# A change to a kernel

A Trainium2 kernel in raw Bass. Each change is traced through the code before it is run; then its result is given, and at the end why.

## The inputs

From the reference program:

~~~python
kernel_name = 'mk_flamingo_gated_d1_seqx_r4_1a95cb'
~~~

The reference program's inputs, by name, type and shape:

~~~text
x: float32 [8, 100, 512]
ctx_1024: float32 [8, 361, 256]
mask_BxS2_bf1: bool [8, 361]
g_xattn: float32 [1]
g_ffn: float32 [1]
L0_xattn_Wq: float32 [512, 2048]
L0_xattn_Wk: float32 [256, 1024]
L0_xattn_Wv: float32 [256, 1024]
L0_xattn_Wo: float32 [2048, 512]
L0_ffn_w_ln1: float32 [512]
L0_ffn_wq: float32 [512, 512]
L0_ffn_bq: float32 [512]
L0_ffn_wk: float32 [512, 512]
L0_ffn_bk: float32 [512]
L0_ffn_wv: float32 [512, 512]
L0_ffn_bv: float32 [512]
L0_ffn_wo: float32 [512, 512]
L0_ffn_w_ln2: float32 [512]
L0_ffn_w_router: float32 [512, 8]
L0_ffn_w_gate_e: float32 [8, 512, 352]
L0_ffn_w_up_e: float32 [8, 512, 352]
L0_ffn_w_down_e: float32 [8, 352, 512]
L0_ffn_w_sh_gate: float32 [512, 1408]
L0_ffn_w_sh_up: float32 [512, 1408]
L0_ffn_w_sh_down: float32 [1408, 512]
L0_ffn_w_sh_eg: float32 [512, 1]
~~~

## The kernel

This version passes the check below. Parts that the changes do not touch are left out, as marked.

~~~python
from contextlib import ExitStack
from itertools import chain
import numpy as np
import concourse.bass as bass
from concourse import mybir
F = mybir.dt.float32
R = mybir.dt.float32r
BF = mybir.dt.bfloat16
U8 = mybir.dt.uint8
U32 = mybir.dt.uint32
I32 = mybir.dt.int32
ALU = mybir.AluOpType
ACT = mybir.ActivationFunctionType
AX = mybir.AxisListType.X
B, T, D = 8, 100, 512
# ... lines 16 to 19 left out
NE, EI = 8, 352
HB = 4
HT = HB * T
# ... lines 23 to 43 left out
class Region:
    def __init__(self, nc, start, end=SB_END):
        self.nc, self.at, self.end = nc, start, end
# ... lines 47 to 52 left out
    def ring(self, name, n, shape, dt=F):
        return [self.place(f"{name}{i}", shape, dt) for i in range(n)]
class Waiter:
    def __init__(self, eng):
        self.eng, self.met = eng, {}
    def wait_ge(self, semaphore, value):
        if self.met.get(id(semaphore), 0) < value:
            self.met[id(semaphore)] = value
            self.eng.wait_ge(semaphore, value)
# ... lines 62 to 103 left out
def norm_groups(half):
    out = []
    for i in range(HB + 2):
        out.append(([("x_stat", half, i)] if i < HB else []) + ([("x_norm", half, i - 1)] if 1 <= i <= HB else [])
                   + ([("x_turn", half, i - 2)] if i >= 2 else []))
    return out
def take(groups, n=None):
    part = groups[:n]
    del groups[:n]
    return [s for g in part for s in g]
def steps_mid():
# ... lines 115 to 117 left out
    yield from take(wo, 1)
    for _ in range(HB + 2):
        yield from take(nx, 1)
        yield from take(wo, 2)
    yield from take(wo)
    yield from take(nx)
    yield ("ctx", 4)
    q = [[("fetch_x",), ("q", 1, n)] for n in range(NH)]
    res = [[("resid", 0)]]
    for i in range(HB):
        res += [[("norm1", i)], [("square", i)] + ([("resid", i + 1)] if i + 1 < HB else [])]
    for _ in range(2 * HB):
        yield from take(q, 1)
        yield from take(res, 1)
    yield from take(res)
    yield ("ct", 4)
    yield ("ctx", 5)
    yield from take(q, 4)
    yield ("ct", 5)
# ... lines 137 to 145 stand in the diff
        return [first, second]
    hidden = [("hidden", j - 1, h)]
    return [first, second[:1] + hidden + second[1:]] if late else [first + hidden, second]
def down_groups(h):
    out = [[("fetch",), ("down", h, f, c)] for f in range(KD) for c in range(3)]
    out[0].insert(0, ("hidden", NJ - 1, h))
    return out
def steps_routed(s1):
    part = ("fetch_e",)
    between = [[("scale", b)] for b in range(B)] + [[("srow", 0, i)] for i in range(HB)]
    for i in range(NB + 1):
# ... lines 157 to 162 left out
        yield from take(s1, 1)
# ... lines 164 to 171 left out
        yield from take(between, 1)
    yield ("give", NB - 1)
def steps_ffn():
    fetch = ("fetch",)
# ... lines 176 to 178 left out
    yield from take(wo, 1)
    yield ("row", 0)
    for i in range(HB):
        yield from take(wo, 3)
        yield fetch
        yield ("turn", i)
        if i + 1 < HB:
            yield ("row", i + 1)
    yield from take(wo)
    yield ("ffn_constants",)
# ... lines 189 to 229 stand in the diff
    for n in (2, 1, 1, 1):
        yield from take(ep, 1)
        yield from take(s0, n)
    yield ("rank",)
    yield from take(s0, 4)
    for _ in range(AHEAD["e"]):
        yield ("fetch_e",)
    for b in range(B):
        yield ("rows", b)
        yield from take(s0, 1)
    yield from take(s0)
    s1 = [g for j in range(NJ) for g in up_groups(j, 1)] + down_groups(1)
    yield from take(s1, 4)
# ... lines 243 to 248 left out
    yield from take(s1, len(s1) - 3)
    for b in range(B):
        yield ("final", b)
    yield from take(s1)
    for i in range(HB):
        yield ("srow", 1, i)
def attention_jobs(half):
    b0, last = half * HB, half * HB + HB - 1
    steps = [(b, g) for b in range(b0, b0 + HB) for g in range(NKV)]
    out = [("k", b0, g) for g in range(3)]
    for i, (b, g) in enumerate(steps):
        if i + 3 < NS:
            out.append(("k", *steps[i + 3]))
        if b == b0 and g < 3:
            out.append(("v", b, 0, g))
        if 3 <= g <= 5:
            out.append(("v", b, 1, g - 3))
        if g == 1 and b > b0:
            out.append(("v", b, 0, 2))
        if b < last and g >= 6:
            out.append(("v", b + 1, 0, g - 6))
# ... lines 270 to 272 left out
class Plan:
    def __init__(self):
# ... lines 275 to 278 left out
        for jobs in self.jobs:
# ... lines 280 to 282 left out
            self.job_end.append(n)
# ... lines 284 to 287 left out
    def weights(self):
# ... lines 289 to 293 left out
        def signal(name, n=1):
            count[name] = count.get(name, 0) + n
# ... lines 296 to 298 left out
        for s in self.ffn:
            if s[0] == "qk":
                f.append(signal("pe_qk"))
            elif s[0] == "vrow":
                f.append(signal("pe_fv", HB))
            elif s[:2] == ("vbat", 0):
                f += [("pe_fv", 2 * 8 + HB)] * KD
            elif s[0] == "po":
                f.append(signal("pe_po"))
            elif s[0] in ("gate", "up", "down"):
                self.value[s] = signal({"gate": "pe_gate", "up": "pe_up", "down": "pe_d"}[s[0]])
                f.append(self.value[s])
# ... lines 311 to 315 left out
        e = [("pe_" + what, i + 1) for what, i, _ in e]
        self.unit_done = {"x": x, "f": f, "e": e}
        raws, at = [], {"x": 0, "f": 0}
# ... lines 319 to 346 left out
        for what, _, n in self.parts:
            self.part_hi.append(signal("act_e"))
            self.part_lo.append(signal("pool_e" if n == 0 and what != "ed" else "dve_e"))
    def banks(self):
        empty = {6: ("dve_pt", 4 * NS), 7: ("dve_o", 2 * NS)}
        self.bank, self.bank_free = {}, {}
        count, n, ring = {}, 0, [6, 7]
# ... lines 354 to 362 left out
        for s in self.ffn:
# ... lines 364 to 381 left out
            elif s[0] == "moe1":
                empty |= {0: ("act_fe", 32), 1: ("act_fe", 32), 2: ("act_fe", 32), 5: ("act_fe", 32), 3: ("act_ft", 16), 4: ("dve_cx", 8)}
                n, ring = 0, list(range(8))
# ... lines 385 to 410 left out
def flamingo_kernel(nc, x, ctx_in, mask, g_x, g_f, Wq, Wk, Wv, Wo, w_ln1, wq, b_q, wk, b_k, wv, b_v, wo,
# ... lines 412 to 416 left out
    def sem(name):
        if name not in handles:
            handles[name] = top.enter_context(nc.semaphore(name))
        return handles[name]
    banks = [top.enter_context(nc.psum_tensor(f"bank{i}", [128, 512], F)) for i in range(8)]
    P_ = Region(nc, SB_START)
# ... lines 423 to 432 left out
    ms = P_.place("ms", [T, B])
    mvz = P_.place("mvz", [T, B, 2])
    rz = P_.place("rz", [T, B])
# ... lines 436 to 443 left out
    eps2 = P_.place("eps2", [T, 1])
    raw = P_.ring("raw", 4, [128, 4, 128])
# ... lines 446 to 453 left out
    CTh = P_.ring("CTh", 2, [128, 2, SP], R)
    CTl = P_.ring("CTl", 2, [128, 2, SP], R)
    mb = P_.place("mb", [T, S])
    craw = P_.place("craw", [128, 3, C])
    ring = {"x": P_.ring("wx", 4, [128, 2, 4, 128], R)}
# ... lines 459 to 465 left out
    for i in range(2):
        PTh.append(A_.place(f"PTh{i}", [128, 3, 2 * T], R))
        PTl.append(A_.place(f"PTl{i}", [128, 3, 2 * T], R))
    SC = A_.ring("SC", 3, [T, 2, S])
    mx = A_.ring("mx", 3, [T, 4, 2])
# ... lines 471 to 473 left out
    X = C_.place("X", [T, HB, D])
    XTh = C_.place("XTh", [128, KD, HT], R)
    XTl = C_.place("XTl", [128, KD, HT], R)
    F_ = Region(nc, ffn0, work0)
    HTh = F_.ring("HTh", 2, [128, KD, HT], R)
    HTl = F_.ring("HTl", 2, [128, KD, HT], R)
    mid0 = F_.at
    QT, KT, V, CXh, CXl = ([None, None] for _ in range(5))
    PQ = []
    for h in range(2):
        QT[h] = F_.place(f"QT{h}", [128, KD, HT])
        KT[h] = F_.place(f"KT{h}", [128, KD, HT])
        V[h] = F_.place(f"V{h}", [T, HB, D])
        CXh[h] = F_.place(f"CXh{h}", [128, KD, HT], R)
        CXl[h] = F_.place(f"CXl{h}", [128, KD, HT], R)
        if h == 0:
            PQ = F_.ring("PQ", 2, [128, 3, HT])
            half1 = F_.at
    bvb = F_.place("bvb", [T, D])
    after1 = F_.at
    ln2b = F_.place("ln2b", [T, D])
    sm = F_.ring("sm", 4, [T, 4, 4])
    WR = F_.place("WR", [128, KD, 10])
# ... lines 497 to 510 left out
    before = F_.place("before", [T, T], BF)
# ... lines 512 to 528 left out
    E_ = Region(nc, work0 + 4 * (KD * HT + HB * D))
    ln1b = E_.place("ln1b", [T, D])
    HR = E_.ring("HR", 3, [T, XW])
    ring["f"] = E_.ring("wf", 6, [128, 2, 4, 128], R)
    y1 = E_.at
    PF = E_.ring("PF", 4, [T, 4, T])
    PTf = E_.ring("PTf", 6, [T, 4, T])
# ... lines 536 to 547 left out
    TM = D0.ring("TM", 2, [128, HT])
    yo = D0.ring("yo", 2, [128, D])
    Y = Region(nc, work0 + 4 * KD * HT + 992).place("Y", [128, KD, HT])
    ring["e"] = Region(nc, half1, after1).ring("we", 6, [128, 2, 2 * EI], R)
    Q_ = Region(nc, y1)
    eraw = Q_.ring("eraw", 6, [128, 2 * EI])
# ... lines 554 to 559 left out
    XB = S1.ring("XB", 2, [128, D])
    A2 = Region(nc, F_.at, work0 + 4 * KD * HT + 992)
    TE = A2.ring("TE", 2, [128, 3 * 128])
    ATh = A2.ring("ATh", 2, [128, 3, 128], R)
    ATl = A2.ring("ATl", 2, [128, 3, 128], R)
# ... lines 565 to 573 left out
    def by_batch(ap):
        return ap.rearrange("p (b t) -> p b t", t=T)
# ... lines 576 to 578 left out
        at = u % 32
# ... lines 580 to 584 left out
    for s in plan.ffn:
# ... lines 586 to 591 left out
        elif s[0] in ("gate", "up"):
            w, j = sh_gate if s[0] == "gate" else sh_up, s[1]
            f_uses.append([(lambda t: t[:, :, :], kpn(w)[:, :, j * 128:(j + 1) * 128])])
        elif s[0] == "down":
            _, h, f, c = s
            v = sh_down.rearrange("(j p) f -> p j f", p=128)[:, :, f * 128:(f + 1) * 128]
            a, n = ((0, 4), (4, 4), (8, 3))[c]
            f_uses.append([(lambda t, n=n: t[:, 0:n, :], v[:, a:a + n, :])])
# ... lines 600 to 608 left out
    def weights(stream, u):
        return ring[stream][u % SLOTS[stream]]
    def part_shape(u):
        what, _, n = plan.parts[u]
# ... lines 613 to 620 left out
    def sync_program(eng):
# ... lines 622 to 630 left out
        def fetch(stream):
# ... lines 632 to 640 left out
        def load_part():
# ... lines 642 to 655 left out
            if what == "ed":
                o, rows = EC[n]
                dst, src = eraw[u % 6][0:rows, 0:D], w_down[e, o:o + rows, :].rearrange("e p n -> (e p) n")
            else:
                dst = eraw[u % 6][:, :].rearrange("p (k n) -> p k n", k=2)
                src = expert_in[what][e, :, 2 * n:2 * n + 2, :].rearrange("e p k n -> (e p) k n")
            eng.dma_start(dst, src).then_inc(sem(f"dma_er{u % 6}"), 16)
# ... lines 663 to 675 left out
        def zero_rows():
# ... lines 677 to 679 left out
            for o in range(0, n, HB * D):
                w = min(HB * D, n - o)
                eng.dma_start(v[:, o:o + w], z[:, 0:w]).then_inc(sem("dma_zero"), 16)
            eng.dma_start(s_sum[TT:TT + 64, :], Z[0:64, HB, :]).then_inc(sem("dma_zero"), 16)
            eng.dma_start(s_sum[TT + 64:TROWS, :], Z[0:64, HB, :]).then_inc(sem("dma_zero"), 16)
        def rotate(h, n):
            at = 8 * h + n
            p = PQ[at % 2]
            sp.wait_ge(sem("act_f"), at + 1)
            for q in range(8):
                a, b = 16 * q, 16 * (q ^ 1)
                eng.dma_start(p[a:a + 16, 1, :], p[b:b + 16, 0, :]).then_inc(sem(f"dma_rot{at % 2}"), 16)
        for i in (1, 3):
            eng.dma_start(X[:, i, :], x[i]).then_inc(sem(f"dma_x{i}"), 16)
        for name, *a in steps_head():
            if name == "fetch_x":
                fetch("x")
            elif name == "kv":
                key_value_weights(*a)
        zero_rows()
        for _ in range(KD):
            fetch("x")
        for name, *a in steps_mid():
            if name == "fetch_x":
                fetch("x")
        for _ in range(KD):
            fetch("x")
        for name, *a in plan.ffn:
            if name == "fetch_x":
                fetch("x")
            elif name == "fetch":
                ahead = 3 if fetched["x"] == n_units["x"] else 1
# ... lines 712 to 718 stand in the diff
                    load_part()
                asked["e"] += 1
            elif name == "xload":
# ... lines 722 to 728 left out
    def scalar_program(eng):
        act = Waiter(eng)
        fetched = {"x": 0, "f": 0, "e": 0}
        def fetch(stream):
# ... lines 733 to 765 left out
        def x_root(half, i):
# ... lines 767 to 769 left out
            eng.activation(rs[:, b:b + 1], mv[:, b, 1:2], ACT.Sqrt, bias=eps1[:, 0:1]).then_inc(sem("act_root"), 1)
# ... lines 771 to 808 left out
        def attention(half):
            b0, last = half * HB, half * HB + HB - 1
# ... lines 811 to 818 left out
            def v_tile(b, hv, c):
                j, n = plan.job["v", b, hv, c], CH[c][1]
                act.wait_ge(sem("pe_j"), j)
                if b > b0:
# ... lines 823 to 837 left out
            for g in range(3):
                k_tile(b0, g)
            for i in range(NS + 3):
# ... lines 841 to 851 left out
                if live:
                    t = half * NS + i
                    act.wait_ge(sem("dve_nmx"), t + 1)
                    for h in range(2):
                        sc = SC[t % 3][:, h, :]
                        eng.activation(sc, sc, ACT.Exp, bias=mx[t % 3][:, 1, h:h + 1], scale=XS,
                                       accum_out=mx[t % 3][:, 2, h:h + 1]).then_inc(sem("act_exp"), 1)
                    if i + 3 < NS:
                        k_tile(*steps[i + 3])
                    if b == b0 and g < 3:
# ... lines 862 to 864 left out
                    if g == 1 and b > b0:
# ... lines 866 to 879 left out
                if i in WO_AT:
                    fetch("x")
# ... lines 882 to 891 left out
        def norm1(b):
            act.wait_ge(sem("dve_var1"), b + 1)
            eng.activation(rs[:, b:b + 1], mv[:, b, 1:2], ACT.Sqrt, bias=eps1[:, 0:1]).then_inc(sem("act_root1"), 1)
            act.wait_ge(sem("dve_x1"), b + 1)
            eng.dma_start(s_sum[b * T:(b + 1) * T, :], XR[:, b % HB, :]).then_inc(sem("dma_st1"), 16)
        def square(b):
            act.wait_ge(sem("dve_ms1"), b + 1)
            eng.activation(rz[:, b:b + 1], ms[:, b:b + 1], ACT.Sqrt, bias=eps2[:, 0:1]).then_inc(sem("act_rz"), 1)
        def turn(b):
            act.wait_ge(sem("pe_ht"), b + 1)
            src = banks[plan.bank["turn", b] if b >= HB else 4 + b % 2][:, 0:KD * T].rearrange("p (k t) -> p k t", k=KD)
# ... lines 903 to 907 left out
            act.wait_ge(sem("pool_const"), CONST["router"])
            eng.dma_start(WR[:, :, 0:NE], kpn(w_router)).then_inc(sem("dma_wr"), 16)
            eng.dma_start(WR[:, :, NE:NE + 1], kpn(sh_eg), allow_slow_non_contiguous=True).then_inc(sem("dma_wr"), 16)
        def qk(h, n):
            at = 8 * h + n
            act.wait_ge(sem("pe_qk"), at + 1)
            if at >= 2:
                act.wait_ge(sem("dve_rope"), at - 1)
            bank = banks[plan.bank["qk", h, n]]
            act.wait_ge(sem("pool_const"), CONST["causal"])
            bias, scale = (bkc, 1.0) if n % 2 else (bqn, -FS)
            eng.activation(PQ[at % 2][:, 0, :], bank[:, 0:HT], ACT.Identity, bias=bias[:, n // 2:n // 2 + 1],
                           scale=scale).then_inc(sem("act_f"), 1)
        def self_attention(n):
            u = n - 3
            if 0 <= u < 32 and u % 2 == 0:
                act.wait_ge(sem("pe_ft"), u + 1)
                if u >= 6:
# ... lines 926 to 933 left out
            if u < 32:
                act.wait_ge(sem("dve_fn"), u + 1)
                if u >= 4:
                    act.wait_ge(sem("pe_ft"), u - 3)
# ... lines 938 to 944 stand in the diff
            if h == 0:
                act.wait_ge(sem("pe_rows"), B)
# ... lines 947 to 956 stand in the diff
            eng.activation(H2h[h][:, :, batch_slice(i)], src, ACT.Copy).then_inc(sem("act_h2"), 1)
        def elog(h):
            act.wait_ge(sem("pe_r"), h + 1)
            eng.activation(LT[:, :], banks[plan.bank["elog", h]][0:10, 0:HT], ACT.Copy).then_inc(sem("act_lt"), 1)
        def esoft(h):
            act.wait_ge(sem("dve_pr"), h + 1)
            eng.activation(pr[:, :, :], pr[:, :, :], ACT.Exp).then_inc(sem("act_pe"), 1)
            eng.activation(L[:, :, NE:NE + 1], L[:, :, NE:NE + 1], ACT.Tanh, scale=0.5).then_inc(sem("act_sg"), 1)
        def gate(j, h):
# ... lines 966 to 973 left out
            else:
                e = eng.activation(TM[n % 2][:, :], bank[:, 0:HT], ACT.Tanh, scale=0.5)
# ... lines 976 to 1018 left out
        def expert_down(i):
# ... lines 1020 to 1023 left out
            eng.activation(yo[i % 2][:, :], banks[plan.bank["ed", i]][:, :], ACT.Copy,
                           scale=weight[:, i:i + 1]).then_inc(sem("act_ey"), 1)
        x_load(0)
        eng.dma_start(ident[:, :], c_id).then_inc(sem("dma_ident"), 16)
        for name, *a in steps_head():
# ... lines 1029 to 1032 left out
            elif name == "fetch_x":
                fetch("x")
# ... lines 1035 to 1072 left out
        for name, *a in plan.ffn:
# ... lines 1074 to 1109 left out
            elif name == "moe0":
                act.wait_ge(sem("pe_po"), KD)
                act.wait_ge(sem("dve_rope"), 16)
# ... lines 1113 to 1132 left out
    def vector_program(eng):
# ... lines 1134 to 1136 left out
        def chained(instruction):
            own[0] += 1
            instruction.then_inc(sem("dve_own"), 1)
            dve.wait_ge(sem("dve_own"), own[0])
# ... lines 1141 to 1144 left out
        def fetch(stream):
# ... lines 1146 to 1176 left out
        def x_norm(half, i):
# ... lines 1178 to 1180 left out
            eng.tensor_scalar(X[:, i, :], X[:, i, :], mv[:, b, 0:1], rs[:, b:b + 1], ALU.subtract,
                              ALU.mult).then_inc(sem("dve_norm"), 1)
# ... lines 1183 to 1195 left out
        def any_valid(b):
            dve.wait_ge(sem("dma_c"), 128)
            eng.tensor_reduce(anyv[:, b:b + 1], mask8[:, b * S:(b + 1) * S], AX, ALU.max).then_inc(sem("dve_any"), 1)
        def attention(half):
            b0, last = half * HB, half * HB + HB - 1
# ... lines 1201 to 1220 left out
            for g in range(3):
                k_tile(b0, g)
            for i in range(NS + 3):
                live = i < NS
                b, g = steps[i] if live else (None, None)
                if live:
                    t = half * NS + i
                    m = mx[t % 3]
                    if g == 0:
                        chained(eng.tensor_scalar(mb[:, :], mask8[:, b * S:(b + 1) * S], 1.0, BIG, ALU.subtract, ALU.mult))
# ... lines 1231 to 1233 left out
                    for h in range(2):
                        dve.wait_ge(sem("pe_s"), 2 * t + h + 1)
                        eng.tensor_tensor_reduce(SC[t % 3][:, h, :], banks[h][0:T, 0:S], mb[:, :], 1.0, -3.0e38, ALU.add,
                                                 ALU.max, m[:, 0, h:h + 1]).then_inc(sem("dve_s"), 1)
                    dve.wait_ge(sem("dve_s"), 2 * t + 2)
                    eng.tensor_scalar(m[:, 1, :], m[:, 0, :], -XS, None, ALU.mult).then_inc(sem("dve_nmx"), 1)
                if 1 <= i <= NS:
                    t = half * NS + i - 1
                    dve.wait_ge(sem("act_exp"), 2 * t + 2)
                    eng.reciprocal(mx[t % 3][:, 3, :], mx[t % 3][:, 2, :]).then_inc(sem("dve_rec"), 1)
# ... lines 1244 to 1250 left out
                if live:
                    if i + 3 < NS:
                        k_tile(*steps[i + 3])
                    if b == b0 and g < 3:
# ... lines 1255 to 1257 left out
                    if g == 1 and b > b0:
# ... lines 1259 to 1271 left out
        def resid(b):
# ... lines 1273 to 1277 left out
            bank = banks[plan.bank["resid", b] if b >= HB else 6 + i % 2]
            stt(XR[:, i, :], bank[0:T, :], tgx[:, 0:1], XR[:, i, :], ALU.mult, ALU.add).then_inc(sem("dve_x1"), 1)
            dve.wait_ge(sem("dve_x1"), b + 1)
            chained(eng.bn_stats(stat[:, b, :], XR[:, i, :]))
            eng.bn_aggr(mv[:, b, :], stat[:, b, :]).then_inc(sem("dve_var1"), 1)
        def norm1(b):
# ... lines 1284 to 1286 left out
            chained(eng.reciprocal(rs[:, b:b + 1], rs[:, b:b + 1]))
            eng.tensor_scalar(Z[:, b, :], XR[:, b % HB, :], mv[:, b, 0:1], rs[:, b:b + 1], ALU.subtract,
                              ALU.mult).then_inc(sem("dve_z"), 1)
            stt(ms[:, b:b + 1], mv[:, b, 1:2], rs[:, b:b + 1], rs[:, b:b + 1], ALU.mult, ALU.mult).then_inc(sem("dve_ms1"), 1)
        def row(b):
# ... lines 1292 to 1296 left out
            chained(eng.reciprocal(rz[:, b:b + 1], rz[:, b:b + 1]))
            stt(HR[b % 3][:, 0:D], Z[:, b, :], rz[:, b:b + 1], ln1b[:, :], ALU.mult, ALU.mult).then_inc(sem("dve_row"), 1)
        def turn(b):
            dve.wait_ge(sem("act_ht"), b + 1)
            src = banks[plan.bank["turn", b] if b >= HB else 4 + b % 2][:, 0:KD * T].rearrange("p (k t) -> p k t", k=KD)
            at = batch_slice(b)
            low(HTl[b // HB][:, :, at], src, HTh[b // HB][:, :, at]).then_inc(sem("dve_ht"), 1)
        def rope(h, n):
            at = 8 * h + n
            p = PQ[at % 2]
            dve.wait_ge(sem(f"dma_rot{at % 2}"), 128 * (at // 2 + 1))
            sin4 = sinT[:, :, :].broadcast_to([128, HB, T])
            chained(eng.tensor_tensor(by_batch(p[:, 1, :]), by_batch(p[:, 1, :]), sin4, ALU.mult))
            dve.wait_ge(sem("pool_cos"), at + 1)
            dst = KT[h] if n % 2 else QT[h]
            eng.tensor_tensor(dst[:, n // 2, :], p[:, 1, :], p[:, 2, :], ALU.add).then_inc(sem("dve_rope"), 1)
        def v_row(k):
            for i in range(HB):
                dve.wait_ge(sem("pe_fv"), HB * k + i + 1)
                dve.wait_ge(sem("dma_c2"), 32)
                eng.tensor_tensor(V[0][:, i, :], banks[i][0:T, :], bvb[:, :], ALU.add).then_inc(sem("dve_v"), 1)
        def v_add(i):
            dve.wait_ge(sem("pe_fv"), HB * KD + i + 1)
            eng.tensor_tensor(V[1][:, i, :], banks[plan.bank["vbat", i]][0:T, :], bvb[:, :], ALU.add).then_inc(sem("dve_v"), 1)
        def f_max(u):
# ... lines 1322 to 1326 left out
            eng.tensor_reduce(m[:, 1, :], src, AX, ALU.min).then_inc(sem("dve_fn"), 1)
        def self_attention(n):
# ... lines 1329 to 1341 left out
                dve.wait_ge(sem("act_cx"), u // 4 + 1)
                low(CXl[h][:, c, :], banks[4][:, 0:HT], CXh[h][:, c, :]).then_inc(sem("dve_cx"), 1)
            u = n - 1
# ... lines 1345 to 1350 stand in the diff
            dve.wait_ge(sem("pe_qk"), 8 * (h + 1))
            dve.wait_ge(sem("pe_fv"), HB * KD + HB * h)
            dve.wait_ge(sem("pe_er"), b + 1)
            eng.tensor_tensor(Z[:, b, :], banks[plan.bank["er", h, i]][0:T, :], Z[:, b, :], ALU.add).then_inc(sem("dve_x2"), 1)
            dve.wait_ge(sem("dve_x2"), b + 1)
# ... lines 1356 to 1369 stand in the diff
                dve.wait_ge(sem("pe_eh"), n - 3 - B + 1)
            stt(HR[n % 3][:, 0:D], Z[:, b, :], rz[:, b:b + 1], ln2b[:, :], ALU.mult, ALU.mult).then_inc(sem("dve_rms"), 1)
        def eh(h, i):
            dve.wait_ge(sem("act_h2"), h * HB + i + 1)
            src = banks[plan.bank["eh", h, i]][:, 0:KD * T].rearrange("p (k t) -> p k t", k=KD)
# ... lines 1375 to 1377 left out
        def esoft(h):
            dve.wait_ge(sem("pe_rt"), h + 1)
            dve.wait_ge(sem("pool_const"), CONST["numbers"])
            src = banks[plan.bank["esoft", h]][0:T, 0:HB * 10].rearrange("p (b n) -> p b n", n=10)
            eng.tensor_copy(L[:, :, :], src).then_inc(sem("dve_l"), 1)
            dve.wait_ge(sem("dve_l"), h + 1)
            chained(eng.tensor_reduce(r1[:, 0, :], L[:, :, 0:NE], AX, ALU.max))
            eng.tensor_tensor(pr[:, :, :], L[:, :, 0:NE], wide(0), ALU.subtract).then_inc(sem("dve_pr"), 1)
        def choose(src, sel):
            chained(eng.tensor_reduce(r1[:, 2, :], src[:, :, :], AX, ALU.max))
            chained(eng.tensor_tensor(sel, src[:, :, :], wide(2), ALU.is_equal))
            chained(eng.tensor_tensor(sel, sel, io8[:, :, :], ALU.mult))
            chained(eng.tensor_reduce(r1[:, 3, :], sel, AX, ALU.max))
            chained(eng.tensor_tensor(sel, io8[:, :, :], wide(3), ALU.is_equal))
        def half_of(t, h):
            return t[:, h * HB:(h + 1) * HB]
        def etop1(h):
            dve.wait_ge(sem("act_pe"), h + 1)
            chained(eng.tensor_reduce(r1[:, 0, :], pr[:, :, :], AX, ALU.add))
            chained(eng.reciprocal(r1[:, 1, :], r1[:, 0, :]))
            chained(eng.tensor_tensor(pr[:, :, :], pr[:, :, :], wide(1), ALU.mult))
            choose(pr, half_of(sel1, h))
            chained(stt(w8[:, :, :], half_of(sel1, h), -4.0, pr[:, :, :], ALU.mult, ALU.add))
        def etop2(h):
            s1, s2 = half_of(sel1, h), half_of(sel2, h)
            choose(w8, s2)
            eng.tensor_tensor(half_of(picks, h), s1, s2, ALU.add).then_inc(sem("dve_route"), 1)
            chained(eng.tensor_tensor(w8[:, :, :], s1, s2, ALU.add))
            stt(half_of(share, h), pr[:, :, :], tgf[:, 0:1], w8[:, :, :], ALU.mult, ALU.mult).then_inc(sem("dve_route"), 1)
            dve.wait_ge(sem("act_sg"), h + 1)
            gs, c = half_of(sg, h), 0.5 if h else 0.25
            chained(eng.tensor_scalar(gs, L[:, :, NE], c, c, ALU.mult, ALU.add))
            eng.tensor_scalar(gs, gs, tgf[:, 0:1], None, ALU.mult).then_inc(sem("dve_route"), 1)
# ... lines 1411 to 1417 left out
        def rank():
# ... lines 1419 to 1423 left out
            chained(eng.tensor_reduce(cnt[:, 0, :], bank[:, B * NE:2 * B * NE].rearrange("p (b e) -> p e b", e=NE), AX, ALU.add))
            n7 = cnt[:, 0, :].rearrange("p (e o) -> p e o", o=1).broadcast_to([128, NE, 7])
            chained(eng.tensor_tensor(over[:, :, :], n7, thr[:, :, :], ALU.is_gt))
            chained(eng.tensor_reduce(cnt[:, 1, :], over[:, :, :], AX, ALU.add))
            chained(eng.tensor_tensor(part8[:, :, :], low8[:, :, :], row8(1), ALU.mult))
            chained(eng.tensor_reduce(cnt[:, 2, :], part8[:, :, :], AX, ALU.add))
            chained(eng.tensor_tensor(past[:, :, :], io20[:, :, :], row8(2, NB), ALU.is_ge))
            chained(eng.tensor_reduce(eidf[:, :], past[:, :, :], AX, ALU.add))
            eng.tensor_scalar(eid[:, :], eidf[:, :], float(NE - 1), None, ALU.min).then_inc(sem("dve_route"), 1)
            chained(eng.tensor_tensor(cnt[:, 3, :], cnt[:, 2, :], cnt[:, 1, :], ALU.subtract))
            ranks = bank[0:T, 0:B * NE].rearrange("p (b e) -> p b e", e=NE)
            eng.scalar_tensor_tensor(out=pos[:, :, :], in0=row8(3, B, T), scalar=128.0, in1=ranks, op0=ALU.mult,
                                     op1=ALU.add).then_inc(sem("dve_route"), 1)
            dve.wait_ge(sem("dve_route"), ROUTE["pos"])
            for c, s in enumerate((sel1, sel2)):
                chained(eng.tensor_tensor(mine[:, :, :], pos[:, :, :], s[:, :, :], ALU.mult))
                chained(eng.tensor_reduce(posf[:, c, :], mine[:, :, :], AX, ALU.add))
            eng.tensor_copy(idx[:, :, :], posf[:, :, :]).then_inc(sem("dve_route"), 1)
            chained(eng.tensor_tensor(begun[:, :, :], io20[:, :, :], row8(3, NB), ALU.is_ge))
            eng.tensor_tensor(begun[:, :, :], begun[:, :, :], past[:, :, :], ALU.subtract).then_inc(sem("dve_route"), 1)
        def rows(b):
# ... lines 1445 to 1453 left out
            stt(HR[n % 3][:, 0:D], Z[:, b, :], rz[:, b:b + 1], ln2b[:, :], ALU.mult, ALU.mult).then_inc(sem("dve_rows"), 1)
        def meta():
# ... lines 1456 to 1458 left out
            chained(eng.tensor_scalar(eidf[:, :], tok, 0.0, spot[:, 0:1], ALU.is_equal, ALU.mult))
            stt(target[:, :], eidf[:, :], -1.0, tok, ALU.add, ALU.add).then_inc(sem("dve_meta"), 1)
            chained(eng.tensor_tensor(begun[:, :, :], metas[:, :, 0:NE], begun[:, :, :], ALU.mult))
            eng.tensor_reduce(weight[:, :], begun[:, :, :], AX, ALU.add).then_inc(sem("dve_meta"), 1)
        def gate(j, h):
# ... lines 1464 to 1468 left out
            stt(tm, tm, 1.0, bank[:, 0:HT], ALU.add, ALU.mult).then_inc(sem("dve_silu"), 1)
        def up(j, h):
# ... lines 1471 to 1476 left out
            eng.tensor_tensor(tm, bank[:, 0:HT], tm, ALU.mult).then_inc(sem("dve_gu"), 1)
# ... lines 1478 to 1484 left out
        def expert_up(i):
# ... lines 1486 to 1488 left out
            eng.tensor_tensor(te, bank[:, 0:EI], te, ALU.mult).then_inc(sem("dve_em"), 1)
# ... lines 1490 to 1492 left out
        def scale(b):
            dve.wait_ge(sem("dve_rows"), 3 * B)
            eng.tensor_scalar(Z[:, b, :], Z[:, b, :], tgf[:, 0:1], None, ALU.mult).then_inc(sem("dve_zf"), 1)
        def shared_row(h, i):
# ... lines 1497 to 1503 left out
            stt(Z[:, b, :], bank[0:T, :], sg[:, b:b + 1], Z[:, b, :], ALU.mult, ALU.add).then_inc(sem("dve_sr"), 1)
        def final(b):
# ... lines 1506 to 1509 left out
            eng.tensor_tensor(Z[:, b, :], Z[:, b, :], sums[:, b, :], ALU.add).then_inc(sem("dve_fin"), 1)
# ... lines 1511 to 1526 left out
        for name, *a in steps_mid():
# ... lines 1528 to 1539 left out
            elif name == "resid":
                resid(*a)
            elif name == "norm1":
                norm1(*a)
        attention(1)
        dve.wait_ge(sem("pe_o"), 2 * NS)
        for name, *a in plan.ffn:
            if name == "fetch":
                fetch("f")
            elif name == "row":
                row(*a)
            elif name == "turn":
                turn(*a)
            elif name == "ffn_constants":
                dve.wait_ge(sem("pe_wo"), 32)
            elif name == "resid":
                resid(*a)
            elif name == "norm1":
                norm1(*a)
            elif name == "rope":
                rope(*a)
            elif name == "vout":
                v_row(KD - 1)
            elif name == "vadd":
                v_add(*a)
            elif name == "at":
# ... lines 1566 to 1573 stand in the diff
                eh(*a)
            elif name == "esoft":
                esoft(*a)
            elif name == "etop1":
                etop1(*a)
            elif name == "etop2":
                etop2(*a)
            elif name == "router_split":
                orders()
            elif name == "moe0":
                dve.wait_ge(sem("pe_po"), KD)
                dve.wait_ge(sem("dve_rope"), 16)
# ... lines 1586 to 1607 left out
            elif name == "scale":
                scale(*a)
# ... lines 1610 to 1613 left out
    def pool_program(eng):
        pool = Waiter(eng)
        fetched = {"x": 0, "f": 0, "e": 0}
        def fetch(stream):
# ... lines 1618 to 1637 left out
        def attention(half):
# ... lines 1639 to 1642 left out
            for i in range(NS + 3):
                if 1 <= i <= NS:
# ... lines 1645 to 1649 left out
                    for h in range(2):
                        sc = SC[t % 3][:, h, :]
                        eng.tensor_scalar(sc, sc, m[:, 3, h:h + 1], anyv[:, b:b + 1], ALU.mult,
                                          ALU.mult).then_inc(sem("pool_p"), 1)
                if i in WO_AT:
                    fetch("x")
# ... lines 1656 to 1671 left out
        def router_split():
            pool.wait_ge(sem("dma_wr"), 32)
            eng.tensor_copy(WRh[:, :, :], WR[:, :, :]).then_inc(sem("pool_const"), 1)
            pool.wait_ge(sem("pool_const"), CONST["split"] - 1)
            eng.tensor_tensor(WRl[:, :, :], WR[:, :, :], f32(WRh[:, :, :]), ALU.subtract).then_inc(sem("pool_const"), 1)
        def rope(h, n):
            at = 8 * h + n
            p = PQ[at % 2]
            pool.wait_ge(sem("act_f"), at + 1)
            cos4 = cosT[:, :, :].broadcast_to([128, HB, T])
            eng.tensor_tensor(by_batch(p[:, 2, :]), by_batch(p[:, 0, :]), cos4, ALU.mult).then_inc(sem("pool_cos"), 1)
        def self_attention(n):
            u = n - 1
            if 0 <= u < 32:
                p, m = PF[u % 4], sm[u % 4]
                pool.wait_ge(sem("dve_fr"), u + 1)
                r4 = m[:, 3, :].rearrange("p (a o) -> p a o", o=1).broadcast_to([T, 4, T])
                eng.tensor_tensor(p[:, :, :], p[:, :, :], r4, ALU.mult).then_inc(sem("pool_fp"), 1)
# ... lines 1690 to 1696 left out
        def give(i):
# ... lines 1698 to 1702 left out
            eng.indirect_dma_start(s_sum, bass.IndirectOffsetOnAxis(ap=target[:, i:i + 1], axis=0), yo[i % 2][:, :], None,
                                   compute_op=ALU.add).then_inc(sem("dma_add"), 16)
# ... lines 1705 to 1711 left out
        eng.memset(eps2[:, :], 1e-6).then_inc(sem("pool_const"), 1)
        for ct in CTh + CTl:
            eng.memset(f32(ct[:, :, S:SP]), 0.0).then_inc(sem("pool_const"), 1)
        for name, *a in steps_head():
            if name == "fetch_x":
                fetch("x")
            elif name == "causal":
                pool.wait_ge(sem("dma_c"), 128)
                pool.wait_ge(sem("dma_ident"), 16)
                eng.tensor_scalar(causb[:, 0, :], Z[:, 0, 0:T], -1.0, None, ALU.mult).then_inc(sem("pool_const"), 1)
                eng.tensor_scalar(bqn[:, :], bqc[:, :], -FS, None, ALU.mult).then_inc(sem("pool_const"), 1)
                eng.tensor_copy(identb[:, :], ident[0:T, 0:T]).then_inc(sem("pool_const"), 1)
        attention(0)
        for name, *a in steps_mid():
            if name == "fetch_x":
                fetch("x")
        attention(1)
        pool.wait_ge(sem("pe_o"), 2 * NS)
        for name, *a in plan.ffn:
            if name == "fetch_x":
                fetch("x")
            elif name == "fetch":
                fetch("f")
            elif name == "ffn_constants":
# ... lines 1736 to 1742 stand in the diff
            elif name == "moe0":
                pool.wait_ge(sem("pe_po"), KD)
                pool.wait_ge(sem("dve_rope"), 16)
            elif name == "moe1":
# ... lines 1747 to 1755 left out
    def tensor_program(eng):
# ... lines 1757 to 1807 left out
        def attention(half):
            b0, last = half * HB, half * HB + HB - 1
            steps = [(b, g) for b in range(b0, b0 + HB) for g in range(NKV)]
# ... lines 1811 to 1848 left out
            for i in range(NS + 3):
# ... lines 1850 to 1861 left out
                if 2 <= i <= NS + 1:
# ... lines 1863 to 1869 left out
                    for c, (o, n) in enumerate(CH):
                        for h in range(2):
                            dst = banks[5][:, (2 * c + h) * T:(2 * c + h + 1) * T] if c < 2 else banks[6][0:n, h * T:(h + 1) * T]
# ... lines 1873 to 1917 left out
        def resid(b):
# ... lines 1919 to 1933 left out
        def turn(b):
# ... lines 1935 to 1952 left out
        def qk(h, n):
            w = unit("f")
            pe.wait_ge(sem("dve_ht"), HB * (h + 1))
            bank = free_bank(("qk", h, n))
            for k in range(KD):
                e = mm3(bank[:, 0:HT], w[:, 0, k, :], w[:, 1, k, :], HTh[h][:, k, :], HTl[h][:, k, :], k == 0, k == KD - 1)
            e.then_inc(sem("pe_qk"), 1)
# ... lines 1960 to 1981 left out
        def f_scores(q):
            h, c = divmod(q, KD)
            pe.wait_ge(sem("dve_rope"), 8 * h + 2 * c + 2)
# ... lines 1985 to 2033 left out
        def po(h, m):
# ... lines 2035 to 2040 left out
        def er(h, i):
# ... lines 2042 to 2046 left out
        def eh(h, i):
# ... lines 2048 to 2053 left out
        def elog(h):
# ... lines 2055 to 2060 left out
        def esoft(h):
# ... lines 2062 to 2083 left out
        def rank():
# ... lines 2085 to 2090 left out
            for b in range(B - 1):
                later = B - 1 - b
                src = picks[:, b:b + 1, :].broadcast_to([T, later, NE])
                dst = bank[0:T, (b + 1) * NE:n].rearrange("p (b e) -> p b e", e=NE)
# ... lines 2095 to 2200 left out
    with top:
        block = top.enter_context(nc.Block())
        @block.sync
        def _(eng):
            sync_program(eng)
        @block.scalar
        def _(eng):
            scalar_program(eng)
        @block.vector
        def _(eng):
            vector_program(eng)
        @block.gpsimd
        def _(eng):
            pool_program(eng)
        @block.tensor
        def _(eng):
# ... lines 2217 to 2232 left out
def kernel(**inputs):
# ... lines 2234 to 2239 left out
    for name in _INS:
# ... lines 2241 to 2244 left out
        args.append(nc.dram_tensor(f"in_{name}_dram", a.shape, _mybir.dt.from_np(a.dtype), kind="ExternalInput").ap())
    for name, a in _constants().items():
        arrays[f"in_{name}_dram"] = a
        args.append(nc.dram_tensor(f"in_{name}_dram", a.shape, _mybir.dt.from_np(a.dtype), kind="ExternalInput").ap())
    for name, shape in (("s_x1", (B, T, D)), ("s_comb", (2, NE + 1, HT))):
        args.append(nc.dram_tensor(name, shape, F, kind="Internal").ap())
    args.append(nc.dram_tensor("out_0_dram", (B, T, D), F, kind="ExternalOutput").ap())
# ... lines 2252 to 2254 left out
~~~

## The check

Each version is built for the chip and then run in the instruction-level simulator with its race detector on. The run must end, and the outputs must be finite and agree with the reference within bounds. A version can fail by a data race, a semaphore race, a deadlock, NaN or inf, wrong values, a read of memory that it has not written, or a refusal by the build. The simulator fills memory that was never written with NaN and refuses most reads of bytes that still belong to an earlier tile.

## Change 1, to the kernel above

~~~diff
--- before.py
+++ after.py
@@ -137,9 +137,11 @@
     yield ("ctx", 6)
     yield from take(q)
 def epilogue_groups(h):
-    return ([[("er", h, i)] for i in range(HB)] + [[("eroot", h), ("erms", h, 0), ("erms", h, 1)]]
-            + [([("erms", h, i + 2)] if i + 2 < HB else []) + [("eh", h, i)] for i in range(HB)]
-            + [[("elog", h)], [("esoft", h)], [("etop1", h)], [("etop2", h)]])
+    out = []
+    for i in range(HB + 2):
+        out.append(([("er", h, i), ("eroot", h, i)] if i < HB else []) + ([("erms", h, i - 1)] if 1 <= i <= HB else [])
+                   + ([("eh", h, i - 2)] if i >= 2 else []))
+    return out + [[("elog", h)], [("esoft", h)], [("etop1", h)], [("etop2", h)]]
 def up_groups(j, h, late=False):
     first, second = [("fetch",), ("gate", j, h)], [("fetch",), ("up", j, h)]
     if j == 0:
@@ -189,41 +191,51 @@
     def vrow(k):
         return [fetch, ("vrow", k)]
     def qk(h, n):
-        return [fetch, ("qk", h, n)]
+        return [fetch, ("qk", h, n), ("rot", h, n)]
     yield from vrow(0) + [("resid", 4)]
     yield from vrow(1) + [("resid", 5), ("norm1", 4), ("square", 4)]
     yield from vrow(2) + [("resid", 6), ("row", 4), ("norm1", 5), ("square", 5)]
     yield from vrow(3) + [("row", 5), ("vout",), ("turn", 4)]
-    yield from qk(0, 0) + [("norm1", 6), ("square", 6), ("rope", 0, 0), ("turn", 5)]
-    yield from qk(0, 1) + [("row", 6), ("rope", 0, 1), ("resid", 7), ("router_split",)]
-    yield from qk(0, 2)
+    yield from qk(0, 0) + [("norm1", 6), ("square", 6), ("turn", 5)]
+    yield from qk(0, 1) + [("row", 6), ("resid", 7)]
+    yield from qk(0, 2) + [("rope", 0, 0), ("turn", 6)]
+    yield from qk(0, 3) + [("norm1", 7), ("square", 7), ("rope", 0, 1), ("router_split",)]
     v = [[("vbat", 0), fetch], [("vadd", 0), ("vbat", 1), fetch], [("vadd", 1), ("vbat", 2)], [("vadd", 2), ("vbat", 3)]]
     po = [[[fetch, ("po", h, m)] for m in range(KD)] for h in range(2)]
-    beside = {0: [("rope", 0, 2), ("turn", 6)], 1: qk(0, 3) + [("norm1", 7), ("square", 7)], 2: [("row", 7)] + qk(0, 4),
-              3: qk(0, 5) + [("turn", 7)], 4: qk(0, 6), 5: qk(0, 7), 6: v[0], 7: v[1], 8: v[2], 9: v[3],
-              10: [("vadd", 3), fetch, fetch] + qk(1, 0), 11: qk(1, 1), 13: qk(1, 2), 15: qk(1, 3), 17: qk(1, 4),
-              18: qk(1, 5), 20: po[0][0], 21: po[0][1], 22: po[0][2], 23: po[0][3], 24: qk(1, 6), 25: qk(1, 7)}
+    beside = {0: [("row", 7), ("rope", 0, 2)], 1: qk(0, 4) + [("turn", 7), ("rope", 0, 3)], 2: qk(0, 5), 3: [("rope", 0, 4)],
+              4: qk(0, 6) + [("rope", 0, 5)], 5: qk(0, 7), 6: [("rope", 0, 6)], 7: v[0] + [("rope", 0, 7)], 8: v[1], 9: v[2],
+              10: v[3], 11: [("vadd", 3), fetch, fetch] + qk(1, 0), 12: qk(1, 1), 13: [("rope", 1, 0)],
+              14: qk(1, 2) + [("rope", 1, 1)], 15: qk(1, 3), 16: [("rope", 1, 2)], 17: [("rope", 1, 3)], 18: qk(1, 4),
+              20: po[0][0] + [("rope", 1, 4)], 21: po[0][1], 22: po[0][2], 23: po[0][3]}
     ep = epilogue_groups(0)
     s0 = [g for j in range(NJ) for g in up_groups(j, 0)]
-    for n in range(8 * HB + 4):
-        group = beside.get(n, [])
-        yield from group
+    for n in range(24):
         yield ("at", n)
-        for s in group:
-            if s[0] == "qk":
-                yield ("rope",) + s[1:]
-        if n >= 24:
-            yield from take(ep, 2 if n < 28 else 1)
-        if n == 26:
-            yield ("moe0",)
-        if n > 32:
-            yield from take(s0, 1)
-    yield from take(ep)
+        yield from beside.get(n, [])
+    yield from take(ep, 1)
+    yield from qk(1, 5)
+    yield from take(ep, 1)
+    yield from qk(1, 6)
+    yield from take(ep, 1)
+    yield ("rope", 1, 5)
+    yield from qk(1, 7)
+    yield from take(ep, 1)
+    yield ("rope", 1, 6)
+    yield from take(ep, 1)
+    yield ("at", 24)
+    yield from take(ep, 1)
+    yield ("rope", 1, 7)
+    yield ("moe0",)
+    for n in range(25, 8 * HB + 4):
+        yield ("at", n)
+        yield from take(s0, 1)
+        yield from take(ep, 1)
     for g in po[1]:
         yield from g
     yield ("moe1",)
     ep = epilogue_groups(1)
-    for _ in range(9):
+    n_ep = len(ep) - 4
+    for _ in range(n_ep):
         yield from take(ep, 1)
         yield from take(s0, 1)
     s0 += down_groups(0)
@@ -712,7 +724,7 @@
                 while fetched["f"] < min(asked["f"] + ahead, n_units["f"]):
                     fetch("f")
                 asked["f"] += 1
-            elif name == "rope":
+            elif name == "rot":
                 rotate(*a)
             elif name == "fetch_e":
                 while fetched["e"] < asked["e"] + 5 and fetched["e"] < n_units["e"]:
@@ -938,7 +950,7 @@
                 p, m, bank = PF[u % 4], sm[u % 4], score_bank[u % 4]
                 for c in range(4):
                     e = eng.activation(p[:, c, :], bank[0:T, c * T:(c + 1) * T], ACT.Exp, bias=m[:, 1, c:c + 1],
-                                       scale=-1.0, accum_out=m[:, 2, c:c + 1])
+                                       scale=-1.0)
                 e.then_inc(sem("act_fe"), 1)
         def po(h, m):
             act.wait_ge(sem("pe_po"), h * KD + m + 1)
@@ -947,10 +959,10 @@
             else:
                 act.wait_ge(sem("pe_er"), HB)
             eng.activation(YTf[:, m, :], banks[plan.bank["po", h, m]][:, 0:HT], ACT.Copy).then_inc(sem("act_ytf"), 1)
-        def eroot(h):
-            b0 = h * HB
-            act.wait_ge(sem("dve_ms2"), b0 + HB)
-            eng.activation(rz[:, b0:b0 + HB], ms[:, b0:b0 + HB], ACT.Sqrt, bias=eps2[:, 0:1]).then_inc(sem("act_rz2"), 1)
+        def eroot(h, i):
+            b = h * HB + i
+            act.wait_ge(sem("dve_ms2"), b + 1)
+            eng.activation(rz[:, b:b + 1], ms[:, b:b + 1], ACT.Sqrt, bias=eps2[:, 0:1]).then_inc(sem("act_rz2"), 1)
         def eh(h, i):
             act.wait_ge(sem("pe_eh"), h * HB + i + 1)
             src = banks[plan.bank["eh", h, i]][:, 0:KD * T].rearrange("p (k t) -> p k t", k=KD)
@@ -1345,6 +1357,7 @@
             if 0 <= u < 32:
                 m = sm[u % 4]
                 dve.wait_ge(sem("act_fe"), u + 1)
+                chained(eng.tensor_reduce(m[:, 2, :], PF[u % 4][:, :, :], AX, ALU.add))
                 eng.reciprocal(m[:, 3, :], m[:, 2, :]).then_inc(sem("dve_fr"), 1)
         def er(h, i):
             b = h * HB + i
@@ -1356,14 +1369,12 @@
             chained(eng.bn_stats(stat[:, b, :], Z[:, b, :]))
             chained(eng.bn_aggr(mvz[:, b, :], stat[:, b, :]))
             stt(ms[:, b:b + 1], mvz[:, b, 0:1], mvz[:, b, 0:1], mvz[:, b, 1:2], ALU.mult, ALU.add).then_inc(sem("dve_ms2"), 1)
-        def eroot(h):
-            b0 = h * HB
-            dve.wait_ge(sem("act_rz2"), h + 1)
-            chained(eng.reciprocal(rz[:, b0:b0 + HB], rz[:, b0:b0 + HB]))
         def erms(h, i):
             b = h * HB + i
             n = B + b
             dve.wait_ge(sem("dma_c2"), 32)
+            dve.wait_ge(sem("act_rz2"), b + 1)
+            chained(eng.reciprocal(rz[:, b:b + 1], rz[:, b:b + 1]))
             if n - 3 < B:
                 dve.wait_ge(sem("pe_ht"), n - 3 + 1)
             else:
@@ -1566,8 +1577,6 @@
                 self_attention(*a)
             elif name == "er":
                 er(*a)
-            elif name == "eroot":
-                eroot(*a)
             elif name == "erms":
                 erms(*a)
             elif name == "eh":
@@ -1736,7 +1745,7 @@
                 ffn_constants()
             elif name == "router_split":
                 router_split()
-            elif name == "rope":
+            elif name == "rot":
                 rope(*a)
             elif name == "at":
                 self_attention(*a)
~~~

### Trace

1. Hunks in order.
 - `epilogue_groups`: `eroot` becomes per batch; each `er`, `eroot`, `erms`, `eh` is staggered over HB + 2 = 6 groups, then four routing groups.
 - `steps_ffn`: each `qk` is followed by a new step `("rot", h, n)`. `rope` is placed by hand, later than before. `norm1`, `square`, `turn`, `row`, `po` and `vbat` move too. The first five groups of the epilogue of half 0 move ahead of `at` 24 and are mixed with `qk(1, 5..7)`. `n_ep` replaces 9.
 - Sync loop: `rotate` runs at `rot`. It touches `PQ`, `act_f` and `dma_rot`.
 - Scalar `self_attention`: `accum_out` into `sm[..][:, 2]` is dropped.
 - Scalar `eroot(h, i)`: one column of `ms` and `rz`; `dve_ms2`, `act_rz2`.
 - Vector `self_attention`: `tensor_reduce` of `PF` into `m[:, 2, :]`.
 - Vector `eroot` is removed; its wait and reciprocal move into `erms`, per batch.
 - Vector dispatch loses `eroot`. Pool `rope` runs at `rot`.

2. Epilogue semaphores. `er` increments `dve_ms2` once per batch. Scalar `eroot(h, i)` waits for `b + 1`, so b = 0 needs 1 and b = 7 needs 8. It increments `act_rz2` once per batch, and `erms` waits `act_rz2 >= b + 1`: 1 for b = 0, 8 for b = 7. The old wait, `h + 1`, is gone with the old function. The reciprocal of `rz[:, b:b+1]` is chained before `stt(HR..., rz[:, b:b + 1], ...)`, so the same-engine read after write is covered by `dve_own`; the Trainium skill asks for such a semaphore. In group i, Vector does `er(i)` then `erms(i - 1)`, whose root Scalar issued a group earlier. This closes.

3. The softmax sum. Could `PF` be scaled by Pool before Vector has summed it? Vector waits `act_fe >= u + 1`, reduces `PF[u % 4]` over the last axis ([T, 4, T] to [T, 4]), is chained, then the reciprocal increments `dve_fr`. Pool `self_attention` waits `dve_fr >= u + 1` before its in-place multiply. `m[:, 2, :]` has only Vector as its writer now. All operands are SBUF float32 on VectorE. Closed by `pool.wait_ge(sem("dve_fr"), u + 1)`.

4. `PQ` reuse with `rot` split from `rope`. There are two slots. `rotate(h, n)` and Pool `rope(h, n)` both wait `act_f >= at + 1`. Scalar `qk` issues the activation behind that count only after
`if at >= 2: act.wait_ge(sem("dve_rope"), at - 1)`.
For at = 2 that is `dve_rope >= 1`, so `rope(0, 0)` has finished with slot 0. For at = 3 it is `dve_rope >= 2`, so `rope(0, 1)` has finished with slot 1. For at = 15 it is 14, that is `rope(1, 5)`. No overwrite of a live slot is possible; the price is that Scalar stops at `qk(at)` until Vector has done `rope(at - 2)`.

5. That price raises a question: does any `rope(at - 2)` now stand in Vector's stream behind something that needs Scalar work placed after `qk(at)`? Going through the new list:
 - at = 2: `qk(0, 2)`, `rot`, then `rope(0, 0)`. The rope follows the qk, but nothing for Vector lies between them. The rope needs `dma_rot0 >= 128` and `pool_cos >= 1`, both of which come from `act_f >= 1`. That increment was made at `qk(0, 0)`. No cycle.
 - at = 3: `yield from qk(0, 3) + [("norm1", 7), ("square", 7), ("rope", 0, 1), ("router_split",)]`. Here `norm1(7)` lies between `qk(0, 3)` and `rope(0, 1)`.
 - at = 4: `rope(0, 2)` is in `beside[0]`, `qk(0, 4)` in `beside[1]`. In order.
 - at = 5: `rope(0, 3)` in `beside[1]`, `qk(0, 5)` in `beside[2]`. In order.
 - at = 6, 7: ropes 4 and 5 at `beside[3]` and `[4]`, `qk(0, 6)` at 4 and `qk(0, 7)` at 5. In order.
 - at = 8, 9: ropes 6 and 7 at 6 and 7, the qks at 11 and 12. In order.
 - at = 10 to 13: ropes (1, 0) at 13, (1, 1) at 14, (1, 2) at 16, (1, 3) at 17; `qk(1, 2)` at 14 after 13, `qk(1, 3)` at 15, `qk(1, 4)` at 18, `qk(1, 5)` after 23. In order.
 - at = 14, 15: `rope(1, 4)` at 20 before `qk(1, 6)`, and `rope(1, 5)` just before `qk(1, 7)`. In order.
 Only at = 3 needs following up.

6. The streams around at = 3.
 Scalar: `qk(0, 3)` waits `pe_qk >= 4`, then `dve_rope >= 2`. Its `norm1(7)` is the next step in the list after `rot`, and holds the only increment that takes `act_root1` to 8: `eng.activation(rs[:, b:b + 1], ...).then_inc(sem("act_root1"), 1)`.
 Vector: after `turn(6)` come `norm1(7)` and then `rope(0, 1)`. Its printed loop dispatches `norm1` and `rope` directly in list order. `norm1(7)` begins its arithmetic with `chained(eng.reciprocal(rs[:, b:b + 1], rs[:, b:b + 1]))`, on the column that Scalar's Sqrt writes. The waits at the head of Vector `norm1` are left out. The data dependence requires `act_root1 >= 8` there, since `act_root1` is the increment attached to that write.
 The second increment of `dve_rope` is at the end of Vector `rope(0, 1)`, behind `norm1(7)`.
 Hence Scalar at `qk(0, 3)` waits for `rope(0, 1)`; Vector stands at `norm1(7)` waiting for Scalar's `norm1(7)`, which is behind `qk(0, 3)`. `dve_rope` stays at 1.

7. Can anything break the ring? `dve_rope` is incremented only in Vector `rope`. Pool's and Sync's moves to `rot` make the rotated and cosine parts ready early, but do not increment it. Scalar's own dispatch for `qk` and `norm1` in the FFN list is left out. If it acts on each name in list order, as the other engines' printed loops do, the cycle is closed. Were Scalar to run `qk` at the `rope` step instead, the cycle would go; yet `rot` waits `act_f`, and moving it ahead of `rope` would then buy nothing. The old list is consistent with list order: `rope(0, 1)` came before `qk(0, 2)`, and `qk(0, 3)` with `norm1(7)` came a trip later, so no qk waited on a later rope.

8. Remaining places. `moe0` waits `dve_rope >= 16`; `rope(1, 7)` is yielded just before it. `n_ep` = 10 − 4 = 6, the count of the staggered groups. Bank assignments for the moved steps are in left-out lines and stay undecided. They matter only after the point in step 6.

9. Forecast. The cycle of step 6 is independent of timing and is met early in the FFN part: Scalar at `qk(0, 3)` on `dve_rope >= 2`, Vector at `norm1(7)` on `act_root1 >= 8`. Nothing found in steps 2 to 4 precedes it. The run should stop with these two engines, and then the others, waiting for ever. The remaining doubt is Scalar's left-out dispatch and the left-out head of Vector `norm1`.

Verdict before the run: it deadlocks (chance of passing: 8 in 100).

### Result

The version deadlocked.

~~~text
DeadlockException: Deadlock detected!
simulate(): machine quiescent with 23 timeline(s) still parked — deadlock:
  core 0 I-11299: parked on SemWait { wait: SyncWait { sync_type: semaphore, id: 176, ant_name: Some("dve_rope"), wait_mode: sem_ge_imm, wait_value: Some(2), wait_reg: None }, receive_overhead_ns: 12 }
  core 0 I-2830: parked on SemWait { wait: SyncWait { sync_type: semaphore, id: 176, ant_name: Some("dve_rope"), wait_mode: sem_ge_imm, wait_value: Some(2), wait_reg: None }, receive_overhead_ns: 8 }
  core 0 I-436: parked on SemWait { wait: SyncWait { sync_type: semaphore, id: 110, ant_name: Some("act_f"), wait_mode: sem_ge_imm, wait_value: Some(4), wait_reg: None }, receive_overhead_ns: 0 }
  core 0 I-5601: parked on SemWait { wait: SyncWait { sync_type: semaphore, id: 163, ant_name: Some("act_root1"), wait_mode: sem_ge_imm, wait_value: Some(8), wait_reg: None }, receive_overhead_ns: 7 }
  core 0 I-7254: parked on SemWait { wait: SyncWait { sync_type: semaphore, id: 110, ant_name: Some("act_f"), wait_mode: sem_ge_imm, wait_value: Some(4), wait_reg: None }, receive_overhead_ns: 35 }
[cut]
~~~

## Trying a fix

Step 6 found this: one `dve_rope` wait for 2 is Scalar's at `qk(0, 3)`, and `act_root1` for 8 is Vector's at `norm1(7)`. Both `act_f` waits for 4 follow from it. The list is cut. `rope(0, 1)` must precede `norm1(7)`; Scalar's slot guard must stay.

~~~diff
--- before.py
+++ after.py
@@ -200,5 +200,5 @@
     yield from qk(0, 1) + [("row", 6), ("resid", 7)]
     yield from qk(0, 2) + [("rope", 0, 0), ("turn", 6)]
-    yield from qk(0, 3) + [("norm1", 7), ("square", 7), ("rope", 0, 1), ("router_split",)]
+    yield from qk(0, 3) + [("rope", 0, 1), ("norm1", 7), ("square", 7), ("router_split",)]
     v = [[("vbat", 0), fetch], [("vadd", 0), ("vbat", 1), fetch], [("vadd", 1), ("vbat", 2)], [("vadd", 2), ("vbat", 3)]]
     po = [[[fetch, ("po", h, m)] for m in range(KD)] for h in range(2)]
~~~

Vector now raises `dve_rope` to 2 using inputs that follow from `act_f >= 2`. Scalar can then finish `qk(0, 3)` and run `norm1(7)`, for which Vector waits only afterwards. No count or space total changes, and the later ropes precede the qks that need them. The risk is a fault hidden so far: the earlier epilogue and shared-expert steps use left-out bank and region lines. A pass is more likely than not. Chance of passing: 77 in 100.

The patched version passed the check.

The run confirms that this cycle is gone and that the check finds no further fault; the patched version was not run on a chip. The patch cures the fault and keeps change 1's other placements. It gives up only the chance for Vector to run `norm1(7)` ahead of `rope(0, 1)`. "`rope(0, 1)` must precede `norm1(7)`" is too strong: `norm1(7)` listed before `qk(0, 3)` would also open this cycle.

## Why change 1 failed

The deciding rule comes from the code: each engine meets its waits in list order, so the step that frees a slot may not stand behind work that the waiting engine does only after its wait. The starting kernel had the same slot wait, but there `rope(0, 1)` came before `qk(0, 2)`. A chip would hang too (not run): the Trainium skill's page on debugging hangs lists unsatisfiable semaphore waits as a cause.

The trace in hindsight. The forecast was right, and steps 5 and 6 decide the case. Recounted: the `dve_rope` waits for at = 2 to 15 need 1 to 14, and only at = 3 has Scalar-dependent Vector work between the `qk` and the rope it needs; `n_ep` is 10 − 4 = 6. Steps 6, 7 and 9 rested on the left-out Scalar dispatch and the left-out head of Vector's `norm1`; the result bears out both readings. The last sentence of step 8 is too wide: `qk(0, 3)` is itself a moved step, and Tensor fills its bank before the increment that takes `pe_qk` to 4, which Scalar awaits ahead of the point in step 6. The failing run did not reach the later bank assignments that step 8 left open; the patched version ran through them and passed.

To carry over. When a schedule change delays the step that frees a ring slot, compare each slot wait's count with the position of the increment that meets it, and check that the freeing engine needs nothing before that increment, directly or through a third engine, from work the waiting engine has queued behind that wait.
